# A change to a kernel

A Trainium2 kernel in raw Bass. Each change is traced through the code before it is run; then its result is given, and at the end why.

## The inputs

From the reference program:

~~~python
kernel_name = 'mk_gnn_resnorm_d1_gnn_r16_466f2a'
~~~

The reference program's inputs, by name, type and shape:

~~~text
x: float32 [3125, 128]
src: int32 [100000]
dst: int32 [100000]
edge_type_5: int32 [100000]
L0_gnn_W_Q: float32 [5, 8, 128, 16]
L0_gnn_W_K: float32 [5, 8, 128, 16]
L0_gnn_W_V: float32 [5, 8, 128, 16]
L0_gnn_attn_bias: float32 [5, 8]
L0_gnn_out_proj_w: float32 [128, 128]
L0_gnn_out_proj_b: float32 [128]
L0_gnn_ln_gamma: float32 [128]
L0_gnn_ln_beta: float32 [128]
~~~

## The kernel

This version passes the check below. Parts that the changes do not touch are left out, as marked.

~~~python
import concourse.bass as bass
from concourse import mybir
from contextlib import ExitStack
from dataclasses import dataclass, field
N = 3125
E = 100000
R = 5
H = 8
D = 16
C = 128
NB = 25
NQ = 196
HQ = 100
NQP = 2 * HQ
NT = 4 * NQ
KEYS = N * R
DUP_ROW = KEYS + 128
ROWS = 16128
QW = C + H
AW = C + H
NEG = -1.0e9
FAR = -1.0e30
LOW = -1.0e38
TINY = 2.0 ** -100
EPS = 1e-5
SPAN = 24
SLOTS = 64
KR = 15
OR = 4
AR = 4
MR = 3
PUT_M = range(1, 64)
PF = 3
POOL = 12000
COUNT = 21
STG = 4
G = 3
STREAM = 66
NW = STREAM
LASTW = NW - 1
QW512 = 512
GH = G * R * H
MROW = 641
F32 = mybir.dt.float32
BF16 = mybir.dt.bfloat16
I32 = mybir.dt.int32
U32 = mybir.dt.uint32
ALU = mybir.AluOpType
ACT = mybir.ActivationFunctionType
AX = mybir.AxisListType
def low_block(q):
    return max(16 * q - 30, 0) // 128
def last_block(q):
    return min((16 * q + 58) // 128, NB - 1)
def turn_of(m):
    if m < 192:
        return m // G, m % G
    if m < NQ:
        return 64 + (m - 192) // 2, (m - 192) % 2
    return STREAM, m - NQ
def quad_of(m):
    i, g = turn_of(m)
    return STREAM * g + i
def home(m):
    if m in (1, 2):
        return KR + m - 1
    if m >= NQ:
        return KR + m - NQ
    return m % KR
FIRST_Q = (0, 8, 16, 17)
def need(b):
    return min(m for m in range(NQ) if low_block(quad_of(m)) <= b <= last_block(quad_of(m)))
LATER_Q = sorted((b for b in range(NB) if b not in FIRST_Q), key=need)
QSTEPS = 7
for _n, _b in enumerate(LATER_Q):
    assert QSTEPS * _n + 6 <= need(_b) - 2, (_n, _b, need(_b))
class Region:
    def __init__(self, ap):
        self.ap = ap
        self.off = 0
    def take(self, shape, dt=F32, parts=128):
        n = 1
        for k in shape:
            n *= k
        words = n if dt not in (BF16,) else (n + 1) // 2
        a = self.ap[0:parts, self.off:self.off + words]
        self.off += words
        if dt != F32:
            a = a.bitcast(dt)
        names = "abcde"[:len(shape)]
        if len(shape) > 1:
            a = a.rearrange(f"p ({' '.join(names)}) -> p {' '.join(names)}",
                            **{m: k for m, k in zip(names, shape)})
        return a
def counts(steps):
    n, at = 0, {}
    for name, times in steps:
        n += times
        at[name] = n
    return at
END = 193
FRONT = [*range(192), 192, 194, 196, 193, 195, 197]
IN_RING, EARLY_HOT = 183, 192
BY_POOL = range(186, 192)
LATE = 19
LATE_ROOTS = [(4, 1), (5, 1), (6, 1), (4, 2), (5, 2), (6, 2), (7, 1), (8, 1), (7, 2), (9, 1), (8, 2), (9, 2)]
def root_count(g, k):
    return 2 * g + k if g < 4 else 9 + LATE_ROOTS.index((g, k))
VSET = counts([
    ("fd", 1), ("same", 1), ("differ", 1), ("reset", 1), ("reld", 1), ("relm", 1), ("pad", 1), ("relk", 1),
    ("n0f", 1), ("n0m", 3), ("kbm", 1), ("v1", 1), ("v2", 1), ("v3", 1), ("v3r", 1), ("wqs", 1), ("negb", 1),
    ("kvi", 1), ("keyf", 1), ("reln", 1), ("ohl", NQ + 2 - EARLY_HOT), ("pen0", 1), ("pen1", 1), ("pen2", 1), ("sel", 1), ("pen", 1),
    ("v6", 1), ("v7", 1), ("v67", 1), ("tot", 1), ("tot1", 1), ("totr", 1), ("flag", 1),
    ("npid", 1), ("one", 1), ("eps", 1), ("tiny", 1), ("LX", 1), ("clamp", 1), ("aggT", 1), ("beb2", 1),
    ("eq0 0", 1), ("eb 0", 1), ("eh 0", 1), ("er 0", 1), ("em 0", 1), ("el 0", 1),
    ("eq0 1", 1), ("eb 1", 1), ("eh 1", 1), ("er 1", 1), ("em 1", 1), ("el 1", 1),
    ("eq0 2", 1), ("eb 2", 1), ("eh 2", 1), ("er 2", 1), ("em 2", 1), ("el 2", 1),
    ("eq0 3", 1), ("eb 3", 1), ("eh 3", 1), ("er 3", 1), ("em 3", 1), ("el 3", 1)])
def steps_of(bound):
    runs, q = [], 0
    while q < NQ:
        end = q
        while end < NQ and bound(end) == bound(q):
            end += 1
        runs.append((q, end, bound(q)))
        q = end
    return runs
LIMITS = [steps_of(lambda q: 128 * (last_block(q) + 1) - 26), steps_of(lambda q: 128 * low_block(q))]
PSET = counts([("id0", 1), ("id", 1), ("pid", 1), ("io32", 1), ("io5", 1), ("ones", 1),
               ("lims", len(LIMITS[0]) + len(LIMITS[1]))])
PIECES = ((0, 2), (2, 6), (6, 13), (13, NB))
X_IN = {4: 0, 8: 1, 12: 2, 16: 3, 20: 4}
X_ADD = {s + 6: k for s, k in X_IN.items()}
def runs(i, lo, hi, shift, size, *more):
    at = [t for t in range(lo + 1, hi) if (512 * i + t + shift) % size == 0 or t in more]
    ends = [lo, *at, hi]
    return list(zip(ends, ends[1:]))
def reach(i, kind):
    lo, hi = {"forward": (0, 512), "backward": (-64, 512), "shift": (-64, 448),
              "total": (-128, 448), "weigh": (-128, 384)}[kind]
    if i == 0:
        lo = 0
    if i == LASTW:
        hi = 576
    return lo, hi
RING = 2048
def forward_runs(i):
    return runs(i, *reach(i, "forward"), 0, 1024, 512)
def backward_runs(i):
    return runs(i, *reach(i, "backward"), 0, RING, 512)[::-1]
def shift_runs(i):
    return runs(i, *reach(i, "shift"), 0, 512)
def sum_runs(i):
    return runs(i, *reach(i, "shift"), 64, RING, 512)
def total_runs(i):
    return runs(i, *reach(i, "total"), 64, RING, 512)[::-1]
def norm_runs(i):
    return runs(i, *reach(i, "weigh"), 64, RING)
def weigh_runs(i):
    return runs(i, *reach(i, "weigh"), 0, RING)
FORWARD = counts([(i, len(forward_runs(i))) for i in range(NW)])
BACKWARD = counts([(i, len(backward_runs(i))) for i in range(NW)])
SHIFT = counts([(i, len(shift_runs(i))) for i in range(NW)])
SUM = counts([(i, len(sum_runs(i))) for i in range(NW)])
TOTAL = counts([(i, len(total_runs(i))) for i in range(NW)])
NORM = counts([(i, len(norm_runs(i))) for i in range(NW)])
WEIGH = counts([(i, len(weigh_runs(i))) for i in range(NW)])
# ... lines 168 to 181 left out
SIZES = (5, 5, 5, 4, 1, 1, 1, 1, 1, 1)
LAST_FRONTS = {186: 195, 187: 196, 188: 196, 189: 197, 190: 197, 191: 197,
               192: 199, 193: 199, 194: 200, 195: 200, 196: 201, 197: 201}
def collected_in(t):
    return t + 2 if t % 3 == 2 else t + 1
def added_in(t):
    return (collected_in(t) + 2) // 3 * 3
def schedule():
# ... lines 190 to 201 left out
    for d in range(NB):
        last = max(f for f in range(NQ + 2) if low_block(quad_of(f)) <= d <= last_block(quad_of(f)))
        ready[d] = added_in(at[last]) + 1 if at[last] + 4 < END else at[last] + 3
    p.order = sorted(range(NB), key=lambda d: (ready[d], d))
# ... lines 206 to 212 left out
    for g, members in enumerate(p.groups):
        n = len(members)
        s = max(ready[p.order[members[-1]]] + 2, free)
        p.root.setdefault(s, []).append((g, 1))
        for k in range(n):
# ... lines 218 to 220 left out
        free = s + n
    p.steps = max(*p.fronts, *p.norm2) + 3
    assert all(len(v) <= 3 for v in p.done.values()) and all(len(v) <= 4 for v in p.fronts.values())
    return p
def build(nc, x_t, x_b, w_kv, w_q, w_o, params, edges, natural, firsts, out):
    ctx = ExitStack()
    with ctx:
        def sb(name, shape, dt=F32):
            return ctx.enter_context(nc.sbuf_tensor(name, shape, dt))
        def ps(name, shape, dt=F32):
            return ctx.enter_context(nc.psum_tensor(name, shape, dt))
        def sem(name):
            return ctx.enter_context(nc.semaphore(name))
        def sems(name, n):
            return [sem(f"{name}{k}") for k in range(n)]
        KV = nc.dram_tensor("KVtab", [NB * 640, 2 * C], F32).ap()
        QT = nc.dram_tensor("Qtab", [NB * 640, QW], F32).ap()
        QF = nc.dram_tensor("Qfast", [NB * 640, 3 * C], BF16).ap()
        MX = nc.dram_tensor("MXtab", [ROWS, H], F32).ap()
        ACC = nc.dram_tensor("ACCtab", [ROWS, AW], F32).ap()
        RK = nc.dram_tensor("Ktab", [NQP, 512], BF16).ap()
        MT = nc.dram_tensor("Mtab", [NQP, 2 * MROW], BF16).ap()
# ... lines 243 to 268 left out
        LT = ps("LT", [128, 1536])
        pp += [LT[:, 0:512], LT[:, 512:1024], ps("pp6", [128, 512]), LT[:, 1024:1536]]
        put = LT[0:GH, 512:1536].bitcast(BF16).rearrange("p (e k) -> p e k", k=2)
        LW = LT[:, 1184:1472].rearrange("p (i j g h) -> p i j g h", i=3, j=4, g=G)
# ... lines 273 to 275 left out
        W = early.take([2, R, C])
# ... lines 277 to 316 left out
        L = room.take([NT * H])
        ne = room.take([128])
        eq = room.take([128])
        tmp = room.take([128])
        dup = room.take([1])
        dfar = room.take([1])
        wf = room.take([1])
        wi = room.take([1], U32)
        widx = room.take([NT], U32)
        GX = room.take([H, 128])
        gmx = room.take([H])
        ex = room.take([H])
        EV = room.take([AW])
        up = room.take([AW])
        ca = room.take([R, AW])
        cs = room.take([R, H])
        cg = room.take([C])
        stq = room.take([2, R, QW])
        assert room.off <= (KR + 2) * 8 * C - NT
        room = Region(pool[:, :])
        res = room.take([NB, C])
        fh = room.take([2, C])
        fst = room.take([2, 6])
        fmv = room.take([2, 2])
        fsd = room.take([2])
        feps = room.take([1])
        assert room.off <= NB * 128 + 2 * R * C
        kv = ring[:, :].rearrange("p (s j c) -> p s j c", s=KR + 2, j=4)
        room = Region(pool[:, :])
        ohr = room.take([OR, 4 * C], BF16)
        ab = room.take([4 * C], BF16)
        prod = room.take([4 * C])
        x_late = room.ap[:, room.off:room.off + (NB - LATE) * C].rearrange("p (o c) -> p o c", c=C)
        stc = room.take([R, 3, C], BF16)
        Fb = room.take([RING], parts=GH)
        Xb = room.take([RING], parts=GH)
        Sb = room.take([RING], parts=GH)
        Wb = room.take([RING], parts=GH)
        assert room.off <= POOL
        Mt = sb("Mt", [GH, 640])
        Et = sb("Et", [GH, 640])
        Tt = sb("Tt", [GH, 704])
        Yt = sb("Yt", [GH, 704])
        mk = sb("mk", [GH, MR, MROW, 2], BF16)
        carry = sb("carry", [GH, 64])
        av = sb("av", [128, AR, 4 * C])
        rkb = sb("rkb", [128, 3, 512], BF16)
        qwin = sb("qwin", [128, 2, 3 * C], BF16)
        xqT = sb("xqT", [128, 2, C])
        ohn = sb("ohn", [128, AR, 4, 32])
        ohl = sb("ohl", [128, NQ + 2 - EARLY_HOT, 4, 32])
        LX = sb("LX", [128, 4, G, H])
        LM = sb("LM", [128, 2, 4 * G, R, H])
        npid = sb("npid", [128, 1])
        one = sb("one", [128, 1])
        epst = sb("epst", [128, 1])
        tiny = sb("tiny", [128, 1])
        st = sb("st", [128, 2, 6])
        mv = sb("mv", [128, 2, 10, 2])
        sd = sb("sd", [128, 2, 10])
        vset, counted, pset = sem("vset"), sem("counted"), sem("pset")
        nat_in, typ_in, first_in, edges_in = sem("nat_in"), sem("typ_in"), sem("first_in"), sem("edges_in")
        xT_in, xb_in, clamp_in = sems("xT_in", len(PIECES)), sems("xb_in", len(X_IN)), sem("clamp_in")
        kvw_in, qw_in, small_in = sems("kvw_in", 2), sem("qw_in"), sem("small_in")
        k_lift, v_lift, r4_lift = sem("k_lift"), sem("v_lift"), sem("r4_lift")
        k_packed, v_packed, r4_packed = sem("k_packed"), sem("v_packed"), sem("r4_packed")
        q_lift, q4_lift = sem("q_lift"), sem("q4_lift")
        kv_stored, qf_stored = sems("kv_stored", STG), sems("qf_stored", len(FIRST_Q))
        rk_stored, mt_stored = sem("rk_stored"), sem("mt_stored")
        tick = sem("tick")
        g_fill, g_tri, tab_filled = sem("g_fill"), sem("g_tri"), sem("tab_filled")
        q_packed, q4_packed, qt_stored = sem("q_packed"), sem("q4_packed"), sem("qt_stored")
        qg_lift, qg4_lift = sem("qg_lift"), sem("qg4_lift")
        ga_vec, ga_mm, ga_in, mx_put = sem("ga_vec"), sem("ga_mm"), sem("ga_in"), sem("mx_put")
        gb_vec, gb_mm, gb_in, gb_exp, acc_put = sem("gb_vec"), sem("gb_mm"), sem("gb_in"), sem("gb_exp"), sem("acc_put")
        gc_in, gc_vec, gc_turn = sem("gc_in"), sem("gc_vec"), sem("gc_turn")
        gf_mm, gf_vec, gf_root, gf_out = sem("gf_mm"), sem("gf_vec"), sem("gf_root"), sem("gf_out")
        x_ready = sem("x_ready")
        kv_in = sems("kv_in", 6)
        rk_in, keys_dist, onehot = sems("rk_in", 3), sem("keys_dist"), sem("onehot")
        qwin_in, tq_stored, xq_in = sems("qwin_in", 3), sems("tq_stored", 2), sems("xq_in", 2)
        qsum, qcut = sem("qsum"), sem("qcut")
        q_expanded, q_times_k, logit = sem("q_expanded"), sem("q_times_k"), sem("logit")
        mask_in, spread_out, kept, turned = sems("mask_in", MR), sem("spread_out"), sem("kept"), sem("turned")
        masks_put, carried, node32_put = sem("masks_put"), sem("carried"), sem("node32_put")
        run_max, full_max, below, exped = sem("run_max"), sem("full_max"), sem("below"), sem("exped")
        run_sum, full_sum, logged, normed, weight = (
            sem("run_sum"), sem("full_sum"), sem("logged"), sem("normed"), sem("weight"))
        attn, nodes, weighed, collected, added = (
            sem("attn"), sem("nodes"), sem("weighed"), sem("collected"), sem("added"))
        late_x, weights_kept, pool_weighed = sem("late_x"), sem("weights_kept"), sem("pool_weighed")
        projected, resid, mean1 = sem("projected"), sem("resid"), sem("mean1")
        root_log, root_done = sem("root_log"), sem("root_done")
        n1_done, g1_done, g2_done, stat2, mean2, n2_done = (
            sem("n1_done"), sem("g1_done"), sem("g2_done"), sem("stat2"), sem("mean2"), sem("n2_done"))
# ... lines 412 to 414 left out
        def group(o):
            return [g for g, members in enumerate(plan.groups) if o in members][0]
        def quads_until(i):
            return len([m for m in range(NQ) if turn_of(m)[0] <= i])
        def collected_until(s):
            return sum(len(v) for k, v in plan.fronts.items() if collected_in(k) <= s)
        def added_until(s):
            return sum(len(v) for k, v in plan.fronts.items() if added_in(k) <= s)
        def parts(ap):
            return ap.rearrange("p (r c) -> p r c", c=C)
        def lift(e, b, to, w, r0, r1):
            return e.matmul(to, xT[:, b * 128:(b + 1) * 128],
                            w[:, r0:r1, :].rearrange("p r c -> p (r c)"), start=True, stop=True)
        def way(e):
            e.wait_ge(vset, VSET["flag"])
            reg = e.alloc_register("way")
            e.reg_load(reg, flag[0:1, 0:1])
            return e.snap(reg, min_val=0, max_val=1)
        def window(e, regs, table, k, scale, last):
            base = k - k % 8
            n = min(8, last - base)
            if k % 8 == 0:
                e.load(regs[:n], table[0:1, base:base + n])
            return e.snap(regs[k % 8], min_val=0, max_val=(N - 1) * scale)
        def at_ring(buf, i, lo, hi, shift):
            p = (512 * i + lo + shift) % RING
            return buf[:, p:p + hi - lo]
        def turned_at(i, lo, hi):
            return LT[0:GH, lo:hi] if lo >= 0 else carry[:, 64 + lo:64 + hi]
        def mask_at(i, kind, lo, hi, shift):
            if lo >= 512:
                i, lo, hi = i + 1, lo - 512, hi - 512
            return mk[:, i % MR, 128 + shift + lo:128 + shift + hi, 1 - kind]
        def bank_of(n):
            if n == 66:
                return pp[3][:, 96:192]
            return pp[{64: 2, 65: 3}.get(n, 6)][:, 0:96]
        def backward_mask(i, lo, hi):
            if i in PUT_M:
                return put[:, 128 + lo:128 + hi, 1]
            return mask_at(i, 0, lo, hi, 1)
        def sum_mask(i, lo, hi):
            if i in PUT_M:
                return put[:, 127 + lo:127 + hi, 0]
            return mask_at(i, 1, lo, hi, 0)
        def total_mask(i, lo, hi):
            if i in PUT_M:
                return put[:, 128 + lo:128 + hi, 0]
            return mask_at(i, 1, lo, hi, 1)
        def sums_at(f):
            if f < END - 12:
                k, bank = (f + 2) % 3, pp[0]
            elif f < END - 10:
                k, bank = f - END + 12, pp[1]
            else:
                k, bank = (f - END + 10) % 3, pp[(f - END + 10) // 3 % 2]
            return bank[:, 32 * k:32 * (k + 1)]
        def project_at(o):
            if o < LATE:
                k = plan.done[step_of[o]].index(o)
                return pp[0][:, 128 * (k + 1):128 * (k + 2)]
            return {19: pp[7][:, 0:128], 20: pp[5][:, 0:128], 21: pp[5][:, 128:256],
                    22: pp[7][:, 128:256], 23: pp[7][:, 256:384], 24: pp[5][:, 256:384]}[o]
        def hot_at(f):
            return ohn[:, f % AR, :, :] if f < EARLY_HOT else ohl[:, f - EARLY_HOT, :, :]
        def mark_nodes(e, f, numbers):
            q = quad_of(FRONT[f])
            return e.tensor_tensor(hot_at(f), reln[:, 4 * q:4 * q + 4, None].broadcast_to([128, 4, 32]),
                                   numbers[:, None, :].broadcast_to([128, 4, 32]), ALU.is_equal)
        def weighed_at(f):
            if f >= IN_RING:
                return kv[:, home(FRONT[f]), :, 0:C]
            return av[:, f % AR, :].rearrange("p (j c) -> p j c", j=4)
        def kept_weights(i):
            return av[:, 0, 96 * (i - 62):96 * (i - 61)]
        def weigh_quad(e, f, weights):
            m = FRONT[f]
            g = turn_of(m)[1]
            return e.tensor_tensor(
                weighed_at(f).rearrange("p j (h d) -> p j h d", d=D),
                kv[:, home(m), :, C:2 * C].rearrange("p j (h d) -> p j h d", d=D),
                weights[:, 32 * g:32 * g + 32].rearrange("p (j h) -> p j h", j=4)[:, :, :, None].broadcast_to(
                    [128, 4, H, D]), ALU.mult)
# ... lines 498 to 525 left out
        def table_stored(e):
            for k in range(STG):
                e.wait_ge(kv_stored[k], 16 * len(range(k, NB, STG)))
        def early_made(e):
            e.wait_ge(vset, VSET["el 3"])
        def queries_stored(e):
            for n in range(len(FIRST_Q)):
                e.wait_ge(qf_stored[n], 16)
        def sync_general(e):
            e.dma_start(xs.rearrange("p b c -> p (b c)"), x_b).then_inc(xb_in[0], 16)
            e.wait_ge(g_fill, 2)
            e.dma_start(MX.rearrange("(p r) c -> p r c", p=128),
                        fillm[:, None, :].broadcast_to([128, ROWS // 128, H])).then_inc(tab_filled, 16)
            e.dma_start(ACC.rearrange("(p r) c -> p r c", p=128),
                        filla[:, None, :].broadcast_to([128, ROWS // 128, AW])).then_inc(tab_filled, 16)
            for b in range(NB):
                e.wait_ge(q_packed, b + 1)
                e.wait_ge(q4_packed, b + 1)
                e.wait_ge(g_fill, 4)
                e.dma_start(QT[b * 640:(b + 1) * 640, :].rearrange("(p r) c -> p (r c)", r=R),
                            stq[:, b % 2, :, :].rearrange("p r c -> p (r c)")).then_inc(qt_stored, 16)
                e.wait_ge(qt_stored, 16 * (b + 1))
            e.wait_ge(acc_put, 16 * NT)
            for b in range(NB):
                if b:
                    e.wait_ge(gc_vec, 9 * b)
                e.dma_start(ca[:, :, :].rearrange("p r c -> p (r c)"),
                            ACC[b * 640:(b + 1) * 640, :].rearrange("(p r) c -> p (r c)", r=R)).then_inc(gc_in, 16)
            e.wait_ge(gf_vec, 1 + 13 * NB)
            e.dma_start(out[0:3072, :].rearrange("(b p) c -> p b c", p=128), res[:, 0:24, :]).then_inc(gf_out, 16)
            e.dma_start(out[3072:N, :], res[0:53, 24, :]).then_inc(gf_out, 16)
            e.wait_ge(mx_put, 16 * NT)
            e.wait_ge(gf_out, 32)
            e.wait_ge(xb_in[0], 16)
        def sync_fast(e):
            kq = [e.alloc_register(f"kq{m}") for m in range(8)]
            def load_keys(m):
                if m == 0:
                    e.wait_ge(rk_stored, 2 * 16)
                if m >= 3:
                    e.wait_ge(keys_dist, m - 2)
                q = quad_of(m)
                e.dma_start(rkb[:, m % 3, :], RK[q:q + 1, :].partition_broadcast(128)).then_inc(rk_in[m % 3], 16)
            def load_q(m):
                q = quad_of(m)
                for b in range(low_block(q), last_block(q) + 1):
                    if b in FIRST_Q:
                        e.wait_ge(qf_stored[FIRST_Q.index(b)], 16)
                    else:
                        n = LATER_Q.index(b)
                        e.wait_ge(tq_stored[n % 2], 16 * (n // 2 + 1))
                if m >= 2:
                    e.wait_ge(q_expanded, m - 1)
                e.dma_start(qwin[:, m % 2, :],
                            QF[bass.ds(window(e, kq, kbm, m, R, NQ), 128), :]).then_inc(qwin_in[m % 3], 16)
            def load_x(n):
                if n >= 2:
                    e.wait_ge(qsum, 6 * (n - 2) + 4)
                b = LATER_Q[n]
                e.dma_start(xqT[:, n % 2, :], x_t[:, b * 128:(b + 1) * 128]).then_inc(xq_in[n % 2], 16)
            def load_masks(i):
                if i == 0:
                    e.wait_ge(mt_stored, 2 * 16)
                if i >= MR:
                    e.wait_ge(full_sum, TOTAL[i - MR])
                for g in range(G):
                    q = STREAM * g + i
                    e.dma_start(mk[g * R * H:(g + 1) * R * H, i % MR, :, :].rearrange("p e k -> p (e k)"),
                                MT[q:q + 1, :].partition_broadcast(R * H)).then_inc(mask_in[i % MR], 16)
            def put_early(n):
                e.wait_ge(vset, VSET[f"el {n}"])
                q = FIRST_Q[n]
                e.dma_start(QF[q * 640:(q + 1) * 640, :].rearrange("(p r) c -> p (r c)", r=R),
                            eqb[:, n, :, :, :].rearrange("p r m c -> p (r m c)")).then_inc(qf_stored[n], 16)
            for m in range(3):
                load_keys(m)
            for i in range(MR):
                load_masks(i)
            load_x(0)
            load_x(1)
            put_early(0)
            put_early(1)
            load_q(0)
            put_early(2)
            load_q(1)
            put_early(3)
            for s in range(plan.steps):
                n = s // QSTEPS
                if s % QSTEPS == 6 and n < len(LATER_Q):
                    b = LATER_Q[n]
                    e.wait_ge(qcut, 6 * (n + 1))
                    e.dma_start(QF[b * 640:(b + 1) * 640, :].rearrange("(p r) c -> p (r c)", r=R),
                                stc[:, :, :, :].rearrange("p r m c -> p (r m c)")).then_inc(tq_stored[n % 2], 16)
                if s + 3 < NQ:
                    load_keys(s + 3)
                if s + 2 < NQ:
                    load_q(s + 2)
                if s % QSTEPS == 0 and 1 <= n and n + 1 < len(LATER_Q):
                    load_x(n + 1)
                if s in X_IN:
                    k = X_IN[s]
                    e.dma_start(xs[:, 5 * k:5 * k + 5, :].rearrange("p b c -> p (b c)"),
                                x_b[:, 5 * k * C:(5 * k + 5) * C]).then_inc(xb_in[k], 16)
                if s in plan.total and plan.total[s] + MR <= NW:
                    load_masks(plan.total[s] + MR)
                for o in plan.norm2.get(s, []):
                    b = plan.order[o]
                    e.wait_ge(n2_done, o + 1)
                    n = min(128, N - b * 128)
                    e.dma_start(out[b * 128:b * 128 + n, :], hb[0:n, o % 10, :]).then_inc(out_put[o % 10], 16)
            for o in range(NB - 10, NB):
                e.wait_ge(out_put[o % 10], 16 * (o // 10 + 1))
            for n in (len(LATER_Q) - 2, len(LATER_Q) - 1):
                e.wait_ge(tq_stored[n % 2], 16 * (n // 2 + 1))
            for k in range(len(X_IN)):
                e.wait_ge(xb_in[k], 16)
        def sync(e):
            sync_setup(e)
            with e.If(way(e)):
                sync_general(e)
            with e.Else():
                sync_fast(e)
                queries_stored(e)
            table_stored(e)
            e.wait_ge(rk_stored, 2 * 16)
            e.wait_ge(mt_stored, 2 * 16)
            e.wait_ge(clamp_in, G * 16)
        def scalar_setup(e):
            for k, (lo, hi) in enumerate(PIECES):
                e.dma_start(xT[:, lo * 128:hi * 128], x_t[:, lo * 128:hi * 128]).then_inc(xT_in[k], 16)
            e.dma_start(wq.rearrange("p r c -> p (r c)"), w_q).then_inc(qw_in, 16)
            e.dma_start(small[:, :], params.partition_broadcast(128)).then_inc(small_in, 16)
            e.dma_start(woT[:, :], w_o).then_inc(small_in, 16)
            for b in range(NB):
                e.wait_ge(k_lift, b + 1)
                if b >= STG:
                    e.wait_ge(kv_stored[b % STG], 16 * (b // STG))
                e.activation(stg[:, b % STG, 0:4, 0:C], parts(pp[b % 2][:, :]), ACT.Copy).then_inc(k_packed, 1)
                e.wait_ge(v_lift, b + 1)
                e.activation(stg[:, b % STG, 0:4, C:2 * C], parts(pp[2 + b % 2][:, :]), ACT.Copy).then_inc(v_packed, 1)
                e.wait_ge(r4_lift, b + 1)
                e.activation(stg[:, b % STG, 4, :], pp[4 + b % 2][:, 0:2 * C], ACT.Copy).then_inc(r4_packed, 1)
        def scalar_general(e):
            early_made(e)
# ... lines 670 to 682 left out
        def scalar_fast(e):
            def keys(m):
# ... lines 685 to 693 left out
                if m >= OR:
                    e.wait_ge(q_expanded, m - OR + 1)
                e.activation(ohr[:, m % OR, :], ab[:, :], ACT.Relu, bias=one[:, 0:1], scale=-1.0).then_inc(onehot, 1)
            def take_q(s):
                n, turn = divmod(s, QSTEPS)
                if turn < 6 and n < len(LATER_Q):
                    half, part = divmod(turn, 3)
                    r0, r1 = (0, 4) if half == 0 else (4, R)
                    e.wait_ge(qsum, 6 * n + turn + 1)
                    if n >= 1:
                        e.wait_ge(tq_stored[(n - 1) % 2], 16 * ((n - 1) // 2 + 1))
                    e.activation(stc[:, r0:r1, part, :], parts(pp[1][:, 0:(r1 - r0) * C]), ACT.Copy).then_inc(qcut, 1)
            def exp_shift(i):
                lo, hi = reach(i, "shift")
                e.wait_ge(below, SHIFT[i])
                if i >= 1:
                    e.wait_ge(run_sum, SUM[i - 1])
                e.activation(Et[:, 0:hi - lo], at_ring(Xb, i, lo, hi, 64), ACT.Exp, scale=-1.0).then_inc(exped, 1)
            def keep_turned(i):
                e.wait_ge(below, SHIFT[i])
                e.activation(carry[:, :], LT[0:GH, 448:512], ACT.Copy).then_inc(carried, 1)
            def put_masks(i):
                e.wait_ge(mask_in[i % MR], 48 * (i // MR + 1))
                e.wait_ge(full_sum, TOTAL[i - 1])
                for lo, hi in ((0, 512), (512, 640)):
                    if lo:
                        e.wait_ge(spread_out, i + 1)
                    e.activation(LT[0:GH, 512 + lo:512 + hi],
                                 mk[:, i % MR, 1 + lo:1 + hi, :].rearrange("p e k -> p (e k)").bitcast(F32),
                                 ACT.Copy).then_inc(masks_put, 1)
            def log_total(i):
                lo, hi = reach(i, "weigh")
                e.wait_ge(full_sum, TOTAL[i])
                e.activation(Tt[:, 0:hi - lo], Tt[:, 0:hi - lo], ACT.Ln, bias=tiny[0:GH, 0:1]).then_inc(logged, 1)
            def exp_weigh(i):
                lo, hi = reach(i, "weigh")
                e.wait_ge(normed, NORM[i])
                for a, b in weigh_runs(i):
                    if i >= 4:
                        e.wait_ge(attn, i - 3)
                    e.activation(at_ring(Wb, i, a, b, 0), Yt[:, a - lo:b - lo], ACT.Exp, scale=-1.0).then_inc(weight, 1)
            def root(g, k):
                lo, hi = plan.groups[g][0], plan.groups[g][-1] + 1
                y = sd[:, k - 1, lo % 10:(hi - 1) % 10 + 1]
                if k == 1:
                    e.wait_ge(mean1, 2 * hi)
                else:
                    e.wait_ge(mean2, hi)
                e.activation(y, mv[:, k - 1, lo % 10:(hi - 1) % 10 + 1, 1], ACT.Ln, bias=epst[:, 0:1]).then_inc(root_log, 1)
                e.wait_ge(root_log, root_count(g, k))
                e.activation(y, y, ACT.Exp, scale=-0.5).then_inc(root_done, 1)
# ... lines 745 to 766 left out
            def keep_weights(i):
                e.wait_ge(attn, i + 1)
                e.wait_ge(collected, BY_POOL[0] - 3)
                e.activation(kept_weights(i), bank_of(i), ACT.Copy).then_inc(weights_kept, 1)
# ... lines 771 to 786 left out
        def scalar(e):
            scalar_setup(e)
            with e.If(way(e)):
                scalar_general(e)
            with e.Else():
                scalar_fast(e)
# ... lines 793 to 895 left out
        def vector_general(e):
# ... lines 897 to 913 left out
            with e.Fori(0, NT) as i:
# ... lines 915 to 949 left out
                e.wait_ge(ga_vec, i * 21 + 19)
                e.tensor_reduce(gmx[:, :], GX[:, :, :], AX.X, ALU.max).then_inc(ga_vec, 1)
                e.wait_ge(ga_vec, i * 21 + 20)
                e.tensor_tensor(gmx[:, :], gmx[:, :], gm[:, :], ALU.max).then_inc(ga_vec, 1)
                e.wait_ge(mx_put, i * 16 + 16)
            with e.Fori(0, NT) as i:
# ... lines 956 to 1014 left out
        def vector_fast(e):
            n0 = [e.alloc_register(f"n0{m}") for m in range(8)]
            def add(f):
                m = FRONT[f]
                lo, hi = (1, 32) if m in (1, 2) else (0, 1) if m >= NQ else (0, 32)
                to = aggT[:, bass.ds(window(e, n0, n0m, m, 1, NQ + 2), 32)][:, lo:hi]
                if f:
                    e.wait_ge(added, f)
                e.tensor_tensor(to, to, sums_at(f)[:, lo:hi], ALU.add).then_inc(added, 1)
            def residual(o):
                if o >= 10:
                    e.wait_ge(n2_done, o - 9)
                    e.wait_ge(out_put[o % 10], 16 * (o // 10))
                e.tensor_tensor(hb[:, o % 10, :], project_at(o), xs[:, plan.order[o], :], ALU.add).then_inc(resid, 1)
            def bias(k):
                e.wait_ge(xb_in[k], 16)
                e.tensor_tensor(xs[:, 5 * k:5 * k + 5, :], xs[:, 5 * k:5 * k + 5, :],
                                bob[:, None, :].broadcast_to([128, 5, C]), ALU.add).then_inc(x_ready, 1)
            def shift(i):
                base = reach(i, "backward")[0]
                e.wait_ge(full_max, BACKWARD[i])
                if i >= 1:
                    e.wait_ge(carried, i)
                if i >= 2:
                    e.wait_ge(normed, NORM[i - 2])
                for a, b in shift_runs(i):
                    e.scalar_tensor_tensor(at_ring(Xb, i, a, b, 64), Mt[:, a - base:b - base], clamp[:, 0:1],
                                           turned_at(i, a, b), ALU.max, ALU.subtract).then_inc(below, 1)
            def total(i):
                base = reach(i, "total")[0]
                e.wait_ge(run_sum, SUM[i])
                if i >= 1:
                    e.wait_ge(normed, NORM[i - 1])
                for k, (a, b) in enumerate(total_runs(i)):
                    if k:
                        e.wait_ge(full_sum, (TOTAL[i - 1] if i else 0) + k)
                    e.tensor_tensor_scan(
                        Tt[:, a - base:b - base][:, ::-1], total_mask(i, a, b)[:, ::-1],
                        at_ring(Sb, i, a, b, 64)[:, ::-1], 0.0 if k == 0 else Tt[:, b - base:b - base + 1],
                        ALU.mult, ALU.max).then_inc(full_sum, 1)
            def times_key(m):
                e.wait_ge(q_expanded, m + 1)
                e.wait_ge(kv_in[m % 6], 64 * (m // 6 + 1))
                if m >= 1:
                    e.wait_ge(logit, m)
                e.tensor_tensor(
                    prod[:, :].rearrange("p (j c) -> p j c", j=4),
                    pp[2 + m % 2][:, :].rearrange("p (j c) -> p j c", j=4),
                    kv[:, home(m), :, 0:C], ALU.mult).then_inc(q_times_k, 1)
            def logits(m):
                i, g = turn_of(m)
                e.wait_ge(q_times_k, m + 1)
                if i >= 3:
                    e.wait_ge(spread_out, i - 2)
                if i == 3:
                    e.wait_ge(kept, 1)
                if m == 0:
                    e.wait_ge(node32_put, 1)
                e.tensor_reduce(LW[:, i % 3, :, g, :], prod[:, :].rearrange("p (j h d) -> p j h d", j=4, d=D),
                                AX.X, ALU.add).then_inc(logit, 1)
            def one_hot(f):
                if f >= AR:
                    e.wait_ge(collected, f - AR + 1)
                mark_nodes(e, f, node32).then_inc(nodes, 1)
            def by_type(i, w, n):
                e.tensor_tensor(
                    LM[:, i % 2, :, :, :],
                    w.rearrange("p j g h -> p (j g) h")[:, :, None, :].broadcast_to([128, 12, R, H]),
                    pen[:, n, :, :, :].rearrange("p j g r -> p (j g) r")[:, :, :, None].broadcast_to([128, 12, R, H]),
                    ALU.add).then_inc(spread_out, 1)
            def masked(i):
                e.wait_ge(logit, quads_until(i))
                if i >= 2:
                    e.wait_ge(turned, i - 1)
                by_type(i, LW[:, i % 3, :, :, :], i)
                if i == 0:
                    e.tensor_copy(LX[:, :, 0:2, :], LW[:, 0, :, 1:3, :]).then_inc(kept, 1)
            def masked_again():
                e.wait_ge(kept, 1)
                e.wait_ge(turned, LASTW)
                by_type(LASTW + 1, LX, NW)
            def weigh(f):
                m = FRONT[f]
                i, g = turn_of(m)
                e.wait_ge(attn, i + 1 if i < LASTW else NW + 1)
                if f < IN_RING:
                    if f >= AR:
                        e.wait_ge(collected, f - AR + 1)
                else:
                    e.wait_ge(logit, min(m + 1, NQ))
                weigh_quad(e, f, bank_of(i)).then_inc(weighed, 1)
            def norm_sum(i):
                base = reach(i, "weigh")[0]
                e.wait_ge(logged, i + 1)
                if i >= 1:
                    e.wait_ge(weight, WEIGH[i - 1])
                for a, b in norm_runs(i):
                    e.tensor_tensor(Yt[:, a - base:b - base], at_ring(Xb, i, a, b, 64), Tt[:, a - base:b - base],
                                    ALU.add).then_inc(normed, 1)
            def forward(i):
# ... lines 1115 to 1120 left out
                for k, (a, b) in enumerate(forward_runs(i)):
                    if i or k:
                        e.wait_ge(run_max, (FORWARD[i - 1] if i else 0) + k)
                    e.tensor_tensor_scan(
                        at_ring(Fb, i, a, b, 0), mask_at(i, 0, a, b, 0), turned_at(i, a, b),
                        at_ring(Fb, i, a - 1, a, 0) if i or k else LOW, ALU.add, ALU.max).then_inc(run_max, 1)
            def backward(i):
                base = reach(i, "backward")[0]
# ... lines 1129 to 1133 left out
                for k, (a, b) in enumerate(backward_runs(i)):
                    if k:
                        e.wait_ge(full_max, (BACKWARD[i - 1] if i else 0) + k)
                    e.tensor_tensor_scan(
                        Mt[:, a - base:b - base][:, ::-1], backward_mask(i, a, b)[:, ::-1],
                        at_ring(Fb, i, a, b, 0)[:, ::-1], LOW if k == 0 else Mt[:, b - base:b - base + 1],
                        ALU.add, ALU.max).then_inc(full_max, 1)
            def sums(i):
                base = reach(i, "shift")[0]
                e.wait_ge(exped, i + 1)
                if i >= 3:
                    e.wait_ge(full_sum, TOTAL[i - 3])
                for k, (a, b) in enumerate(sum_runs(i)):
                    if i or k:
                        e.wait_ge(run_sum, (SUM[i - 1] if i else 0) + k)
                    e.tensor_tensor_scan(
                        at_ring(Sb, i, a, b, 64), sum_mask(i, a, b), Et[:, a - base:b - base],
                        at_ring(Sb, i, a - 1, a, 64) if i or k else 0.0, ALU.mult, ALU.add).then_inc(run_sum, 1)
            def first_stats(o):
                e.wait_ge(resid, o + 1)
                if o:
                    e.wait_ge(mean1, 2 * o)
                e.bn_stats(st[:, 0, :], hb[:, o % 10, :]).then_inc(mean1, 1)
                e.wait_ge(mean1, 2 * o + 1)
                e.bn_aggr(mv[:, 0, o % 10, :], st[:, 0, :]).then_inc(mean1, 1)
            def scaled(o):
                y = hb[:, o % 10, :]
                e.wait_ge(root_done, root_count(group(o), 1))
                e.scalar_tensor_tensor(y, y, mv[:, 0, o % 10, 0:1], gab[:, :], ALU.subtract, ALU.mult).then_inc(n1_done, 1)
            def with_features(o):
                y = hb[:, o % 10, :]
                e.wait_ge(n1_done, o + 1)
                x = xs[:, plan.order[o], :]
                if o >= LATE:
                    e.wait_ge(late_x, o - LATE + 1)
                    x = x_late[:, o - LATE, :]
                e.scalar_tensor_tensor(y, y, sd[:, 0, o % 10:o % 10 + 1], x, ALU.mult, ALU.add).then_inc(g1_done, 1)
            def with_beta(o):
                y = hb[:, o % 10, :]
                e.wait_ge(g1_done, o + 1)
                e.tensor_tensor(y, y, beb2[:, :], ALU.add).then_inc(g2_done, 1)
            def second_stats(o):
                if o < LATE:
                    e.wait_ge(g2_done, o + 1)
                else:
                    e.wait_ge(g1_done, o + 1)
                if o:
                    e.wait_ge(mean2, o)
                e.bn_stats(st[:, 1, :], hb[:, o % 10, :]).then_inc(stat2, 1)
            def second_mean(o):
                e.wait_ge(stat2, o + 1)
                e.bn_aggr(mv[:, 1, o % 10, :], st[:, 1, :]).then_inc(mean2, 1)
            def result(o):
                m = o % 10
                e.wait_ge(root_done, root_count(group(o), 2))
                e.tensor_scalar(hb[:, m, :], hb[:, m, :], mv[:, 1, m, 0:1], sd[:, 1, m:m + 1], ALU.subtract,
                                ALU.mult).then_inc(n2_done, 1)
# ... lines 1191 to 1353 left out
        def vector(e):
            vector_setup(e)
            with e.If(way(e)):
                vector_general(e)
            with e.Else():
                vector_fast(e)
# ... lines 1360 to 1401 left out
        def gpsimd_fast(e):
            for m in range(NQ):
# ... lines 1404 to 1407 left out
                if m >= 3:
                    e.wait_ge(q_expanded, m - 2)
                if m >= KR:
                    e.wait_ge(weighed, m - KR + 1)
                    e.wait_ge(q_times_k, m - KR + 1)
                if m >= 6:
                    e.wait_ge(kv_in[m % 6], 64 * (m // 6))
                q = quad_of(m)
                for j in range(4):
                    e.indirect_dma_start(
                        kv[:, home(m), j, :], None, KV,
                        bass.IndirectOffsetOnAxis(kvi[:, 4 * q + j:4 * q + j + 1], 0)).then_inc(kv_in[m % 6], 16)
            for n in (len(LATER_Q) - 2, len(LATER_Q) - 1):
                e.wait_ge(tq_stored[n % 2], 16 * (n // 2 + 1))
            e.wait_ge(x_ready, len(X_ADD))
# ... lines 1423 to 1428 left out
        def gpsimd(e):
            gpsimd_setup(e)
            with e.If(way(e)):
                gpsimd_general(e)
            with e.Else():
                gpsimd_fast(e)
        def projects_until(s):
            return sum(len(v) for k, v in plan.done.items() if k <= s)
# ... lines 1437 to 1468 left out
                    e.wait_ge(r4_packed, NB - 1 + n)
                lift(e, q, pp[5 - n % 2][:, 0:C], wq, 4, 5).then_inc(q4_lift, 1)
        def tensor_general(e):
            KR_, LB0, LB1, TT = pp[0][:, 0:128], pp[1], pp[2], pp[3][:, 0:AW]
            e.wait_ge(k_packed, NB)
            e.wait_ge(v_packed, NB)
            e.wait_ge(r4_packed, NB)
            for b in range(NB):
                if b >= 2:
                    e.wait_ge(q_packed, b - 1)
                lift(e, b, pp[b % 2][:, :], wq, 0, 4).then_inc(qg_lift, 1)
                if b >= 2:
                    e.wait_ge(q4_packed, b - 1)
                lift(e, b, pp[2 + b % 2][:, 0:C], wq, 4, 5).then_inc(qg4_lift, 1)
            e.wait_ge(q_packed, NB)
            e.wait_ge(q4_packed, NB)
            with e.Fori(0, NT) as i:
                e.wait_ge(ga_vec, i * 21 + 1)
                e.matmul(KR_, gkc[:, 0:1].broadcast_to([128, 128]), ident[:, :], start=True, stop=True).then_inc(ga_mm, 1)
                e.wait_ge(ga_vec, i * 21 + 16)
                for h in range(H):
                    last = e.matmul((LB0, LB1)[h // 4][:, (h % 4) * 128:(h % 4 + 1) * 128],
                                    lg[:, h:h + 1].broadcast_to([128, 128]), ident[:, :], start=True, stop=True)
                last.then_inc(ga_mm, 1)
            with e.Fori(0, NT) as i:
                e.wait_ge(gb_vec, i * 8 + 1)
                e.matmul(KR_, gkc[:, 0:1].broadcast_to([128, 128]), ident[:, :], start=True, stop=True).then_inc(gb_mm, 1)
                e.wait_ge(gb_vec, i * 8 + 7)
                e.matmul(TT, eq[:, :], EV[:, :], start=True, stop=True).then_inc(gb_mm, 1)
            for b in range(NB):
                e.wait_ge(gc_vec, 9 * b + 8)
                e.transpose(pp[4][:, 0:128], cg[:, :], ident[:, :]).then_inc(gc_turn, 1)
            e.wait_ge(gc_vec, 9 * NB)
            e.wait_ge(small_in, 2 * 16)
            for b in range(NB):
                e.wait_ge(gf_vec, 1 + (13 * (b - 1) + 1 if b else 0))
                e.matmul(pp[6][:, 0:128], aggT[:, b * 128:(b + 1) * 128], woT[:, :], start=True,
                         stop=True).then_inc(gf_mm, 1)
        def tensor_fast(e):
            def queries(m):
                e.wait_ge(onehot, m + 1)
                e.wait_ge(qwin_in[m % 3], 16 * (m // 3 + 1))
                if m >= 2:
                    e.wait_ge(q_times_k, m - 1)
                for j in range(4):
                    for k in range(3):
                        last = e.matmul(pp[2 + m % 2][:, j * C:(j + 1) * C], ohr[:, m % OR, j * C:(j + 1) * C],
                                        qwin[:, m % 2, k * C:(k + 1) * C], start=(k == 0), stop=(k == 2))
                last.then_inc(q_expanded, 1)
            def turn(i, n):
                first = 512 * (i - min(i, LASTW))
                to = LT[0:GH, first:first + 4 * n].rearrange("p (n j) -> p n j", j=4)
                e.wait_ge(spread_out, i + 1)
                if i >= 1:
                    e.wait_ge(below, SHIFT[min(i, LASTW) - 1])
                    e.wait_ge(carried, min(i, LASTW))
                if i > LASTW:
                    e.wait_ge(full_sum, TOTAL[PUT_M[-1]])
                for j in range(4):
                    last = e.transpose(to[:, :, j],
                                       LM[0:n, i % 2, :, :, :].rearrange("p a r h -> p (a r h)")[:, j * GH:(j + 1) * GH],
                                       ident[0:n, 0:n])
                last.then_inc(turned, 1)
            def back(n):
                e.wait_ge(weight, WEIGH[min(n + 1, LASTW)])
                if n == 0:
                    e.wait_ge(vset, VSET["el 3"])
                elif n == 63:
                    e.wait_ge(weights_kept, 1)
                elif n == 64:
                    e.wait_ge(q_times_k, NQ - 1)
                elif n >= 65:
                    e.wait_ge(q_times_k, NQ)
                else:
                    e.wait_ge(weighed, quads_until(n - 1))
                to = bank_of(n).rearrange("p (g j h) -> p g j h", g=G, j=4)
                p = 512 * n % RING
                m = 128 if n < 66 else 16
                for j in range(4):
                    last = e.matmul(to[0:m, :, j, :],
                                    Wb[:, p:p + 4 * m].rearrange("p (n j) -> p n j", j=4)[:, :, j],
                                    sel.rearrange("p g h -> p (g h)"), start=True, stop=True)
                last.then_inc(attn, 1)
            def collect(f):
                if f in BY_POOL:
                    e.wait_ge(pool_weighed, f - BY_POOL[0] + 1)
                else:
                    e.wait_ge(weighed, f + 1 if f < BY_POOL[0] else f + 1 - len(BY_POOL))
                if f < EARLY_HOT:
                    e.wait_ge(nodes, f + 1)
                else:
                    e.wait_ge(vset, VSET["ohl"])
                for j in range(4):
                    last = e.matmul(sums_at(f), weighed_at(f)[:, j, :], hot_at(f)[:, j, :],
                                    start=(j == 0), stop=(j == 3))
                last.then_inc(collected, 1)
            def project(o):
                b = plan.order[o]
                e.matmul(project_at(o), aggT[:, b * 128:(b + 1) * 128], woT[:, :], start=True,
                         stop=True).then_inc(projected, 1)
            def make_q(n, turn):
                half, part = divmod(turn, 3)
                r0, r1 = (0, 4) if half == 0 else (4, R)
                P = pp[1][:, 0:(r1 - r0) * C]
# ... lines 1573 to 1586 left out
            for s in range(END):
# ... lines 1588 to 1596 left out
                for f in range(collected_until(s - 1), collected_until(s)):
                    collect(f)
                n, part = divmod(s, QSTEPS)
                if part < 6 and n < len(LATER_Q):
                    make_q(n, part)
                for i in plan.back.get(s, []):
                    back(i)
            e.wait_ge(qcut, 6 * len(LATER_Q))
            collect(181)
            queries(194)
# ... lines 1607 to 1650 left out
        def tensor(e):
            tensor_setup(e)
            with e.If(way(e)):
                tensor_general(e)
            with e.Else():
                tensor_fast(e)
# ... lines 1657 to 1662 left out
def edge_tiles(a, fill):
    import numpy as np
    full = np.full(NQP * 512, fill, np.int32)
    full[:E] = a
    return full.reshape(NQP, 128, 4).transpose(1, 0, 2).reshape(128, 4 * NQP)
def quad_rows(a, lead, tail, head, fill):
    import numpy as np
    full = np.full(lead + NQP * 512 + tail, fill, np.int32)
    full[:lead] = head
    full[lead:lead + E] = a
    n = lead + 512 + tail
    rows = full[(np.arange(NQP) * 512)[:, None] + np.arange(n)[None, :]]
    return rows.reshape(2, HQ, n).transpose(1, 0, 2).reshape(HQ, 2 * n)
def kernel(**inputs):
# ... lines 1677 to 1679 left out
    def by_tile(a):
        return a.reshape(HQ, 2, 128, 4).transpose(0, 1, 3, 2).reshape(HQ, 1024)
    def by_type(w):
        return np.ascontiguousarray(inputs[w]).transpose(2, 0, 1, 3).reshape(C, R * C)
# ... lines 1684 to 1703 left out
    args = [nc.dram_tensor(n, a.shape, mybir.dt.from_np(a.dtype), kind="ExternalInput").ap() for n, a in arrays.items()]
    args.append(nc.dram_tensor("out_0", (N, C), F32, kind="ExternalOutput").ap())
# ... lines 1706 to 1709 left out
~~~

## The check

Each version is built for the chip and then run in the instruction-level simulator with its race detector on. The run must end, and the outputs must be finite and agree with the reference within bounds. A version can fail by a data race, a semaphore race, a deadlock, NaN or inf, wrong values, a read of memory that it has not written, or a refusal by the build. The simulator fills memory that was never written with NaN and refuses most reads of bytes that still belong to an earlier tile.

## Change 1, to the kernel above

~~~diff
--- before.py
+++ after.py
@@ -74,6 +74,11 @@
 QSTEPS = 7
 for _n, _b in enumerate(LATER_Q):
     assert QSTEPS * _n + 6 <= need(_b) - 2, (_n, _b, need(_b))
+def query_loads(s):
+    def step(m):
+        blocks = range(low_block(quad_of(m)), last_block(quad_of(m)) + 1)
+        return max([m - 3] + [QSTEPS * LATER_Q.index(b) + 6 for b in blocks if b in LATER_Q])
+    return [m for m in range(3, NQ) if step(m) == s]
 class Region:
     def __init__(self, ap):
         self.ap = ap
@@ -361,7 +366,7 @@
         carry = sb("carry", [GH, 64])
         av = sb("av", [128, AR, 4 * C])
         rkb = sb("rkb", [128, 3, 512], BF16)
-        qwin = sb("qwin", [128, 2, 3 * C], BF16)
+        qwin = sb("qwin", [128, 3, 3 * C], BF16)
         xqT = sb("xqT", [128, 2, C])
         ohn = sb("ohn", [128, AR, 4, 32])
         ohl = sb("ohl", [128, NQ + 2 - EARLY_HOT, 4, 32])
@@ -574,9 +579,9 @@
                     else:
                         n = LATER_Q.index(b)
                         e.wait_ge(tq_stored[n % 2], 16 * (n // 2 + 1))
-                if m >= 2:
-                    e.wait_ge(q_expanded, m - 1)
-                e.dma_start(qwin[:, m % 2, :],
+                if m >= 3:
+                    e.wait_ge(q_expanded, m - 2)
+                e.dma_start(qwin[:, m % 3, :],
                             QF[bass.ds(window(e, kq, kbm, m, R, NQ), 128), :]).then_inc(qwin_in[m % 3], 16)
             def load_x(n):
                 if n >= 2:
@@ -609,6 +614,7 @@
             put_early(2)
             load_q(1)
             put_early(3)
+            load_q(2)
             for s in range(plan.steps):
                 n = s // QSTEPS
                 if s % QSTEPS == 6 and n < len(LATER_Q):
@@ -618,8 +624,8 @@
                                 stc[:, :, :, :].rearrange("p r m c -> p (r m c)")).then_inc(tq_stored[n % 2], 16)
                 if s + 3 < NQ:
                     load_keys(s + 3)
-                if s + 2 < NQ:
-                    load_q(s + 2)
+                for m in query_loads(s):
+                    load_q(m)
                 if s % QSTEPS == 0 and 1 <= n and n + 1 < len(LATER_Q):
                     load_x(n + 1)
                 if s in X_IN:
@@ -1513,7 +1519,7 @@
                 for j in range(4):
                     for k in range(3):
                         last = e.matmul(pp[2 + m % 2][:, j * C:(j + 1) * C], ohr[:, m % OR, j * C:(j + 1) * C],
-                                        qwin[:, m % 2, k * C:(k + 1) * C], start=(k == 0), stop=(k == 2))
+                                        qwin[:, m % 3, k * C:(k + 1) * C], start=(k == 0), stop=(k == 2))
                 last.then_inc(q_expanded, 1)
             def turn(i, n):
                 first = 512 * (i - min(i, LASTW))
~~~

### Trace

1. The diff, hunk by hunk.
 - A new function `query_loads(s)` lists every m in 3..195 whose step is the maximum of m-3 and `QSTEPS * LATER_Q.index(b) + 6` over its late blocks.
 - `qwin` grows from 2 to 3 slots of 384 BF16, so 1536 to 2304 bytes per partition.
 - `load_q` now waits `q_expanded >= m - 2` for m >= 3 and writes slot `m % 3`. The semaphore `qwin_in[m % 3]` is unchanged.
 - `load_q(2)` is added before the loop.
 - In the loop `load_q(s + 2)` becomes the loads in `query_loads(s)`.
 - `queries(m)` reads `qwin[:, m % 3, ...]`.

2. Is every m loaded once? m = 0, 1, 2 are loaded before the loop. Each m >= 3 has exactly one step value. The largest block term is 7*20+6 = 146, since `LATER_Q` has 21 entries. For m = 195 the step is 192. The old loop reached m = 195 at s = 193 and passed, so `plan.steps` exceeds 192. All 196 loads are issued.

3. Is the order of m kept? This matters because `window` refills `regs` only at `k % 8 == 0`. Neighbouring m belong to different thirds of the quads, so a late block could delay m but not m+1. The assertion gives 7n+6 <= need(b)-2, and need(b) <= m for each block m uses. Hence step(m) is m-3 or m-2, while step(m+1) is at least m-2. The steps never fall, and within one step the list is in ascending m.

4. The tight case, by hand. Block 9 is first needed by quad 69 (16*69+58 = 1162, block 9), which is i = 3, g = 1, m = 10. Block 1 is first needed by quad 5 (138, block 1), m = 15. So n = 0 is block 9 and n = 1 is block 1, with 7+6 = 13 = 15-2. Step(15) = max(12, 13) = 13 and step(16) = 13. Step 12 loads nothing; step 13 loads 15, then 16. At m = 16 the window refills after m = 15 has taken `regs[7]`, so both take the proper register.

5. Could a load wait for a store of a query block that is issued behind it on the sync queue? At s = 13 the store into `QF` comes first in the body, then `load_keys`, then the loads. The wait is `tq_stored[1] >= 16`, which store n = 1 supplies. In general step(m) >= 7n+6 for every late block, so the store is always ahead. m = 2 uses quad 132: (2112-30)//128 = 16 and (2112+58)//128 = 16. Its block is in `FIRST_Q`, and `put_early(2)` precedes it. m = 3, 4, 5 use blocks 0, 8, and 16 with 17, all from `put_early`.

6. Overwrite of a slot still being read. Load m writes slot m % 3, last read by `queries(m - 3)`. `q_expanded >= m - 2` requires queries 0..m-3. The increment sits on the last matmul, and the Trainium skill's TensorE page states that matmuls start and complete in program order. For m = 3: slot 0, wait 1, query 0 done. For m = 100: slot 1, wait 98, query 97 done. For m = 195: slot 0, wait 193, query 192 done. Load 2 goes into the unused slot 2. The write is ordered after the reads.

7. Read before landing. `queries(m)` waits `qwin_in[m % 3] >= 16 * (m // 3 + 1)`. m = 2 waits 16 on semaphore 2; m = 3 waits 32 on semaphore 0. The DMA page warns that two DMAs in flight on one semaphore can fill each other's count. Load m shares its semaphore with load m-3, and it issues only after query m-3 ran, which had waited for the full count of load m-3. At most one is in flight per semaphore, one for each slot.

8. Does the sync queue block earlier than before? Old step s waited `q_expanded >= (s+2) - 1 = s+1`. The new load of s+3 waits s+3-2 = s+1, the same count. A delayed load of s+2 waits only s. Step 0: load 3 waits 1, the count old load 2 waited for. `load_q(2)` before the loop needs only a store already issued.

9. Can the delayed load starve the tensor queue and close a cycle? Load 15 is at s = 13, exactly where the old code put it; every other m is at m-3, one step earlier. The store at s = 13 first waits `qcut >= 12`, which needs tensor work through its step 12. The lines after the loop run `queries(194)`, which suggests query s+1 at tensor step s, so query 13 then; load 13 went out at s = 10. Parts of the tensor loop are left out, but no load is later on the sync queue than before and no query-count wait is stricter at its place. The added block waits are on DMAs already issued. No cycle arises from the moved loads.

10. Is data in `QF` exposed by earlier reading? The loop over `low_block(q)..last_block(q)` keeps all block waits. Could `tq_stored[n % 2]` be met by another store? Store n+2 needs its cuts, which come after the scalar wait on store n+1. That store's own cuts followed the wait on store n. The two stores on one semaphore are therefore successive, and the threshold for n is met by n alone. `stc` reuse is untouched.

11. Names and operands. `m` as a loop variable in `sync_fast` does not disturb `n`, used afterwards by `load_x`. `query_loads` uses only module names defined above it. The matmul operand keeps its shape [128, 128] BF16 in SBUF, at a slot offset of 768 bytes.

12. Space. Growth is 768 bytes per partition. The allocations in the left-out lines prevent forming the total, so a refusal for space cannot be excluded or shown.

13. Forecast: the change should pass. The riskiest new access is the DMA of load m into slot m % 3 a step earlier. It is closed by `e.wait_ge(q_expanded, m - 2)`. The order of the window refills is closed by the `QSTEPS` assertion. The remaining doubt is SBUF space and the unprinted parts of the loops.

Verdict before the run: it passes the check (chance of passing: 90 in 100).

### Result

The version passed the check.

## Why change 1 passed

A near version deadlocked:

~~~text
DeadlockException: Deadlock detected!
simulate(): machine quiescent with 5 timeline(s) still parked — deadlock:
  Core 0: SP waits for an instruction of its own.
  The program has branches, so an instruction said to be still to come may never run.
  Core 0: SP is stuck at I-570 (EventSemaphore, just before kernel.py:579): tq_stored1 (Sem180) is 0 and must be >= 16. SP I-580 (DMACopy, kernel.py:618) would add 16, but comes 4 instructions after this wait, on the same engine; 9 more instructions would add to it.
[cut]
~~~

From that version to this one:

~~~diff
--- before.py
+++ after.py
@@ -75,4 +75,9 @@
 for _n, _b in enumerate(LATER_Q):
     assert QSTEPS * _n + 6 <= need(_b) - 2, (_n, _b, need(_b))
+def query_loads(s):
+    def step(m):
+        blocks = range(low_block(quad_of(m)), last_block(quad_of(m)) + 1)
+        return max([m - 3] + [QSTEPS * LATER_Q.index(b) + 6 for b in blocks if b in LATER_Q])
+    return [m for m in range(3, NQ) if step(m) == s]
 class Region:
     def __init__(self, ap):
@@ -620,6 +625,6 @@
                 if s + 3 < NQ:
                     load_keys(s + 3)
-                if s + 3 < NQ:
-                    load_q(s + 3)
+                for m in query_loads(s):
+                    load_q(m)
                 if s % QSTEPS == 0 and 1 <= n and n + 1 < len(LATER_Q):
                     load_x(n + 1)
~~~

The place most easily broken is the position of `load_q` on the in-order SP queue. `load_q(m)` waits for every late query block in its window, and the store that satisfies `tq_stored[n % 2]` is issued by SP itself, at `s = QSTEPS * n + 6`.

m = 15 is quad 5, whose last block is 1, since 138 // 128 = 1. Block 1 is `LATER_Q[1]`, so its store comes at s = 13. The near version's `load_q(s + 3)` reached m = 15 at s = 12 and waited there. That matches the message: `tq_stored1` is 0 and must be >= 16, while the store that would add 16 comes later on the same engine. The "9 more" fit the ten odd n. The message does not print m, so m = 15 is derived from the code.

`return max([m - 3] + [QSTEPS * LATER_Q.index(b) + 6 ...])` moves load 15 to s = 13, behind the store in the loop body. The deciding rule comes from code and message: a queue cannot pass a wait whose only increments lie behind it. In the kernel before the change, `load_q(s + 2)` protected this, with the assertion `QSTEPS * _n + 6 <= need(_b) - 2`.

Slot reuse is kept by `q_expanded >= m - 2`. It also keeps one load in flight per `qwin_in` semaphore.

On a chip. No chip run of this version is shown, and a pass in the simulator leaves that open.

The trace in hindsight. The forecast was right. Steps 4 and 5 decided it: load 15 falls at s = 13, and the store of block 1 stands ahead of it in the same loop body. Recomputed over all 21 late blocks, only block 1 meets the assertion with equality, so step 9's "every other m is at m-3" holds for the loop. Step 9 rested partly on left-out lines, guessing tensor step s runs query s+1. The pass settles that doubt for the simulator and the build settles the space doubt of step 12.

To carry over. When a prefetch in a hand-ordered queue is moved one step earlier, compute for each item the step at which the same queue issues the store it waits for, and check the tightest item. Here one item, m = 15, had no slack.
